# A change to a kernel

A Trainium2 kernel in raw Bass. Each change is traced through the code before it is run; then its result is given, and at the end why.

## The inputs

The reference program's inputs, by name, type and shape:

~~~text
r_dense_x: float32 [2048, 128]
ids: int32 [2048, 26]
tbl_0: float32 [1250, 128]
tbl_1: float32 [125000, 128]
tbl_2: float32 [1000, 128]
tbl_3: float32 [1000, 128]
tbl_4: float32 [12500, 128]
tbl_5: float32 [1250, 128]
tbl_6: float32 [12500, 128]
tbl_7: float32 [12500, 128]
tbl_8: float32 [1250, 128]
tbl_9: float32 [1250, 128]
tbl_10: float32 [12500, 128]
tbl_11: float32 [12500, 128]
tbl_12: float32 [1250, 128]
tbl_13: float32 [12500, 128]
tbl_14: float32 [1000, 128]
tbl_15: float32 [1000, 128]
tbl_16: float32 [12500, 128]
tbl_17: float32 [1000, 128]
tbl_18: float32 [12500, 128]
tbl_19: float32 [1250, 128]
tbl_20: float32 [1250, 128]
tbl_21: float32 [1250, 128]
tbl_22: float32 [1000, 128]
tbl_23: float32 [1000, 128]
tbl_24: float32 [1250, 128]
tbl_25: float32 [1000, 128]
W_top1: float32 [479, 512]
b_top1: float32 [512]
W_top2: float32 [512, 256]
b_top2: float32 [256]
W_top3: float32 [256, 1]
~~~

## The kernel

This version passes the check below.

~~~python
from contextlib import ExitStack
import numpy as np
import concourse.bass as bass
from concourse import mybir
F32 = mybir.dt.float32
F32R = mybir.dt.float32r
I32 = mybir.dt.int32
ALU = mybir.AluOpType
ACT = mybir.ActivationFunctionType
P = 128
D = 128
TABLES = 26
F = TABLES + 1
HID1, HID2 = 512, 256
HALF = 2 * P
TILES, HALVES = 16, 8
VROWS = 125
CHUNKS = [8] * 8 + [10] * 2
KEPT = len(CHUNKS)
CHUNK_AT = [sum(CHUNKS[:n]) for n in range(KEPT + 1)]
UNIT = 2
UNITS = CHUNK_AT[KEPT] // UNIT
HOTS = 10
PAIRS = KEPT // 2
IDS = 3
SIZES = sorted(set(CHUNKS))
ROW_NO_AT = {n: sum(SIZES[:i]) for i, n in enumerate(SIZES)}
GATHERED = TABLES - KEPT
GROUPS = [range(f, min(f + 4, GATHERED)) for f in range(0, GATHERED, 4)]
TURNS = len(GROUPS)
FEATS = 2
FPAD = 32
BATCH = 8
BATCHES = 4
WIDTH = 3
RECTS = [(3, 5), (6, 8), (9, 11), (12, 14), (15, 18), (18, 20), (21, 24), (24, 26), (1, 2)]
RECT_AT = [sum(x[1] for x in RECTS[:n]) for n in range(len(RECTS))]
ZP_CHUNKS = 4
PACK = 16 * len(RECTS)
OUTS = 7
def feat_turns():
    order = [("tile", 0, n) for n in range(TURNS)] + [("pair", 0, 0), ("pair", 0, 1)]
    for n in range(TURNS):
        order += [("tile", 1, n)]
        if n + 2 < PAIRS:
            order += [("pair", 0, n + 2)]
    order += [("pair", 1, 0), ("pair", 1, 1)]
    for t in range(2, TILES):
        h = t // 2
        if t % 2 == 0:
            order += [("tile", t, 0), ("pair", h, 2), ("tile", t, 1), ("pair", h, 3), ("tile", t, 2),
                      ("tile", t, 3), ("pair", h, 4)]
        else:
            order += [("tile", t, n) for n in range(TURNS)]
            if h + 1 < HALVES:
                order += [("pair", h + 1, 0), ("pair", h + 1, 1)]
    return {x: n for n, x in enumerate(order)}
def units_before(h, n):
    return UNITS * h + CHUNK_AT[n] // UNIT
FEAT_AT = feat_turns()
def bass_dlrm_tower(nc, dense_t, ids_gathered, ids_kept, gathered, kept, w1, b1, w2, b2, w3, out):
    with ExitStack() as ctx:
        def sb(name, shape, dt=F32):
            return ctx.enter_context(nc.sbuf_tensor(name, shape, dt))
        def lo(name, shape):
            at = (nc.sbuf_base + 31) // 32 * 32
            part = ctx.enter_context(nc.sbuf_tensor(name, shape, F32R, align_bytes=32))
            return part, nc.alloc_sbuf_tensor_at(f"{name}_before", shape, F32, offset=at)
        def pb(name, shape):
            return ctx.enter_context(nc.psum_tensor(name, shape, F32))
        def sem(name):
            return ctx.enter_context(nc.semaphore(name))
        ident = sb("ident", [P, P])
        row_int, row_no = sb("row_int", [P, sum(SIZES)], I32), sb("row_no", [P, sum(SIZES)])
        table_hi = sb("table_hi", [VROWS, CHUNK_AT[KEPT], D], F32R)
        table_lo, table = lo("table_lo", [VROWS, CHUNK_AT[KEPT], D])
        ids_now = sb("ids_now", [P, TILES, GATHERED], I32)
        rows = sb("rows", [P, GATHERED, D])
        ids_row = sb("ids_row", [P, IDS, 2, HALF], I32)
        hot = sb("hot", [P, HOTS, UNIT, HALF], F32R)
        dense = sb("dense", [P, HALF])
        feat = [sb(f"feat{i}", [P, P * FPAD]) for i in range(FEATS)]
        stage = sb("stage", [P, KEPT, P])
        z = sb("z", [P, TABLES, P])
        zp = [sb(f"zp{i}", [P, ZP_CHUNKS, HALF]) for i in range(2)]
        w1_sb = sb("w1_sb", [P, ZP_CHUNKS, HID1])
        w2_sb = sb("w2_sb", [P, HID1 // P, HID2])
        w3_sb = sb("w3_sb", [P, HID2 // P])
        b1_sb = sb("b1_sb", [P, HID1 // P])
        b2_sb = sb("b2_sb", [P, HID2 // P])
        hid1 = sb("hid1", [P, HID1 // P, HALF])
        hid2 = sb("hid2", [P, HID2 // P, HALF])
        y = sb("y", [1, HALF])
        ps_feat = [pb(f"ps_feat{i}", [P, 512]) for i in range(2)]
        ps_gram = [pb(f"ps_gram{i}", [P, BATCH, P]) for i in range(2)]
        ps_mlp = [pb(f"ps_mlp{i}", [P, 512]) for i in range(2)]
        constants_set = sem("constants_set")
        ident_ready = sem("ident_ready")
        row_no_ready = sem("row_no_ready")
        pads_ready = sem("pads_ready")
        weights_landed = sem("weights_landed")
        biases_landed = sem("biases_landed")
        table_landed = [sem(f"table_landed{n}") for n in range(KEPT)]
        hi_ready, lo_ready = sem("hi_ready"), sem("lo_ready")
        ids_landed = sem("ids_landed")
        rows_landed = [sem(f"rows_landed{n}") for n in range(TURNS)]
        ids_row_landed = [sem(f"ids_row_landed{i}") for i in range(IDS)]
        dense_landed, dense_put = sem("dense_landed"), sem("dense_put")
        hot_built, hot_free = sem("hot_built"), sem("hot_free")
        turned, emptied = sem("turned"), sem("emptied")
        unstaged = sem("unstaged")
        gram_done = sem("gram_done")
        z_by_act, z_by_dve = sem("z_by_act"), sem("z_by_dve")
        packed = [sem(f"packed{i}") for i in range(4)]
        packed_dense = [sem(f"packed_dense{i}") for i in range(2)]
        mlp_done, mlp_copied = sem("mlp_done"), sem("mlp_copied")
        y_written = sem("y_written")
        block = ctx.enter_context(nc.Block())
        def feature(t, first, stop):
            return feat[t % FEATS][:].rearrange("d (c j f) -> d f j c", j=4, f=FPAD)[:, first:stop, :, :]
        def by_group(x):
            return x.rearrange("d f (j c) -> d f j c", j=4)
        @block.sync
        def _(sp):
            def load_ids_row(h, p):
                at = PAIRS * h + p
                if at >= IDS:
                    sp.wait_ge(hot_built, units_before((at - IDS) // PAIRS, 2 * ((at - IDS) % PAIRS) + 2))
                sp.dma_start(ids_row[:, at % IDS, :, :],
                             ids_kept[2 * p:2 * p + 2, h * HALF:(h + 1) * HALF].partition_broadcast(P)
                             ).then_inc(ids_row_landed[at % IDS], 16)
            def load_table(n):
                sp.dma_start(table[:, CHUNK_AT[n]:CHUNK_AT[n + 1], :].rearrange("p c d -> p (c d)"),
                             kept[n].rearrange("(p c) d -> p (c d)", c=CHUNKS[n])).then_inc(table_landed[n], 16)
            def load_dense(h):
                if h > 0:
                    sp.wait_ge(dense_put, 2 * h)
                sp.dma_start(dense[:], dense_t[:, h * HALF:(h + 1) * HALF]).then_inc(dense_landed, 16)
            def pack(t):
                h = t // 2
                if t % 2 == 0:
                    if h >= 2:
                        sp.wait_ge(mlp_done, OUTS * (h - 2) + HID1 // P)
                    sp.dma_start(zp[h % 2][:, ZP_CHUNKS - 1, :], dense_t[:, h * HALF:(h + 1) * HALF]
                                 ).then_inc(packed_dense[h % 2], 16)
                sp.wait_ge(z_by_act, BATCHES * (t + 1))
                sp.wait_ge(z_by_dve, BATCHES * (t + 1))
                q = 32 * (t % 4)
                for (g, height), at in zip(RECTS, RECT_AT):
                    sp.dma_start(zp[h % 2][at:at + height, 0:WIDTH, P * (t % 2):P * (t % 2 + 1)],
                                 z[q:q + height, g - 1:g - 1 + WIDTH, :]).then_inc(packed[t % 4], 16)
            sp.dma_start(ids_now[:].rearrange("p t f -> p (t f)"), ids_gathered).then_inc(ids_landed, 16)
            for p in range(PAIRS):
                load_ids_row(0, p)
                load_table(2 * p)
                load_table(2 * p + 1)
            load_dense(0)
            sp.dma_start(w1_sb[:], w1).then_inc(weights_landed, 16)
            sp.dma_start(w2_sb[:], w2.rearrange("(k p) m -> p k m", p=P)).then_inc(weights_landed, 16)
            sp.dma_start(w3_sb[:], w3).then_inc(biases_landed, 16)
            sp.dma_start(b1_sb[:], b1).then_inc(biases_landed, 16)
            sp.dma_start(b2_sb[:], b2).then_inc(biases_landed, 16)
            for t in range(TILES + 2):
                h = t // 2
                if t % 2 == 0 and 0 < h < HALVES:
                    load_ids_row(h, 4)
                if t >= 2:
                    pack(t - 2)
                if t % 2 == 0 and h + 1 < HALVES:
                    load_ids_row(h + 1, 0)
                if t % 2 == 1 and h + 1 < HALVES:
                    for p in range(1, 4):
                        load_ids_row(h + 1, p)
                    load_dense(h + 1)
        @block.gpsimd
        def _(pool):
            for n in SIZES:
                nc.gpsimd.iota(row_int[:, ROW_NO_AT[n]:ROW_NO_AT[n] + n], [[1, n]], base=0, channel_multiplier=n
                               ).then_inc(row_no_ready, 1)
            pool.wait_ge(constants_set, 1)
            nc.gpsimd.affine_select(out=ident[:], in_=ident[:], compare_op=ALU.not_equal, fill=1.0, base=0,
                                    pattern=[[-1, P]], channel_multiplier=1).then_inc(ident_ready, 1)
            pool.wait_ge(ids_landed, 16)
            for t in range(TILES):
                for n, group in enumerate(GROUPS):
                    if t >= 1:
                        pool.wait_ge(turned, TURNS * (t - 1) + n + 1)
                    for f in group:
                        nc.gpsimd.indirect_dma_start(
                            rows[:, f, :], None, gathered[f],
                            bass.IndirectOffsetOnAxis(ap=ids_now[:, t, f:f + 1], axis=0),
                        ).then_inc(rows_landed[n], 16)
        @block.tensor
        def _(pe):
            def bank_free(at):
                if at >= 2:
                    pe.wait_ge(emptied, at - 1)
            def turn(t, n):
                if t >= TILES:
                    return
                at = FEAT_AT["tile", t, n]
                pe.wait_ge(rows_landed[n], 16 * len(GROUPS[n]) * (t + 1))
                bank_free(at)
                for k, f in enumerate(GROUPS[n]):
                    mm = nc.tensor.transpose(ps_feat[at % 2][:, k * P:(k + 1) * P], rows[:, f, :], ident[:])
                mm.then_inc(turned, 1)
            def look_up(h, p):
                if h >= HALVES:
                    return
                at = FEAT_AT["pair", h, p]
                bank_free(at)
                for k in range(2):
                    n = 2 * p + k
                    if h == 0:
                        pe.wait_ge(lo_ready, n + 1)
                    for i in range(CHUNKS[n] // UNIT):
                        u = units_before(h, n) + i
                        pe.wait_ge(hot_built, u + 1)
                        for c in range(UNIT):
                            ch = UNIT * i + c
                            for part in (table_hi, table_lo):
                                mm = nc.tensor.matmul(ps_feat[at % 2][:, k * HALF:(k + 1) * HALF],
                                                      part[:, CHUNK_AT[n] + ch, :], hot[0:VROWS, u % HOTS, c, :],
                                                      start=(ch == 0 and part is table_hi),
                                                      stop=(ch == CHUNKS[n] - 1 and part is table_lo))
                        mm.then_inc(hot_free, 1)
            def products(t, b):
                if t < 0 or t >= TILES:
                    return
                x = feat[t % FEATS]
                if b == 0:
                    pe.wait_ge(emptied, max(FEAT_AT["tile", t, TURNS - 1], FEAT_AT["pair", t // 2, PAIRS - 1]) + 1)
                    pe.wait_ge(dense_put, t + 1)
                    if t % 2 == 1:
                        pe.wait_ge(unstaged, t // 2 + 1)
                    if t < FEATS:
                        pe.wait_ge(pads_ready, FEATS)
                at = BATCHES * t + b
                if at >= 2:
                    pe.wait_ge(z_by_act, at - 1)
                    pe.wait_ge(z_by_dve, at - 1)
                for c in range(BATCH):
                    four = x[:, P * (BATCH * b + c):P * (BATCH * b + c + 1)]
                    mm = nc.tensor.matmul(ps_gram[at % 2][:, c, 0:4 * F], four,
                                          four.rearrange("d (j f) -> d j f", f=FPAD)[:, :, 0:F], start=True, stop=True)
                mm.then_inc(gram_done, 1)
            def layer1(h, n):
                if h < 0:
                    return
                at = OUTS * h + n
                if n == 0:
                    for t in (2 * h, 2 * h + 1):
                        pe.wait_ge(packed[t % 4], PACK * (t // 4 + 1))
                    pe.wait_ge(packed_dense[h % 2], 16 * (h // 2 + 1))
                    if h == 0:
                        pe.wait_ge(weights_landed, 16 * 2)
                if at >= 2:
                    pe.wait_ge(mlp_copied, at - 1)
                for c in range(ZP_CHUNKS):
                    mm = nc.tensor.matmul(ps_mlp[at % 2][:, 0:HALF], w1_sb[:, c, n * P:(n + 1) * P], zp[h % 2][:, c, :],
                                          start=(c == 0), stop=(c == ZP_CHUNKS - 1))
                mm.then_inc(mlp_done, 1)
            def layer2(h, n):
                if h < 0:
                    return
                at = OUTS * h + HID1 // P + n
                pe.wait_ge(mlp_copied, at - 1)
                for c in range(HID1 // P):
                    if n == 0:
                        pe.wait_ge(mlp_copied, OUTS * h + c + 1)
                    mm = nc.tensor.matmul(ps_mlp[at % 2][:, 0:HALF], w2_sb[:, c, n * P:(n + 1) * P], hid1[:, c, :],
                                          start=(c == 0), stop=(c == HID1 // P - 1))
                mm.then_inc(mlp_done, 1)
            def layer3(h):
                if h < 0:
                    return
                if h == 0:
                    pe.wait_ge(biases_landed, 16 * 3)
                at = OUTS * h + OUTS - 1
                pe.wait_ge(mlp_copied, at)
                for c in range(HID2 // P):
                    mm = nc.tensor.matmul(ps_mlp[at % 2][0:1, 0:HALF], w3_sb[:, c:c + 1], hid2[:, c, :],
                                          start=(c == 0), stop=(c == HID2 // P - 1))
                mm.then_inc(mlp_done, 1)
            def even(t):
                h = t // 2
                turn(t, 0)
                products(t - 1, 0)
                look_up(h, 2)
                turn(t, 1)
                products(t - 1, 1)
                look_up(h, 3)
                turn(t, 2)
                layer2(h - 3, 0)
                products(t - 1, 2)
                layer2(h - 3, 1)
                turn(t, 3)
                look_up(h, 4)
                products(t - 1, 3)
                layer3(h - 3)
            def odd(t):
                h = t // 2
                for b in range(BATCHES):
                    turn(t, b)
                    products(t - 1, b)
                    layer1(h - 2, b)
                look_up(h + 1, 0)
                look_up(h + 1, 1)
            pe.wait_ge(ident_ready, 1)
            for n in range(TURNS):
                turn(0, n)
            look_up(0, 0)
            look_up(0, 1)
            for n in range(TURNS):
                turn(1, n)
                if n + 2 < PAIRS:
                    look_up(0, n + 2)
            for b in range(BATCHES):
                products(0, b)
            look_up(1, 0)
            look_up(1, 1)
            for t in range(2, TILES, 2):
                even(t)
                odd(t + 1)
            late = HALVES - 3
            products(TILES - 1, 0)
            layer2(late, 0)
            products(TILES - 1, 1)
            layer2(late, 1)
            products(TILES - 1, 2)
            layer3(late)
            products(TILES - 1, 3)
            for h in (late + 1, late + 2):
                for n in range(HID1 // P):
                    layer1(h, n)
                layer2(h, 0)
                layer2(h, 1)
                layer3(h)
        def copy_products(eng, copy, js, done, t, b):
            if t < 0 or t >= TILES:
                return
            at = BATCHES * t + b
            eng.wait_ge(gram_done, at + 1)
            if t >= 4 and b == 0:
                eng.wait_ge(packed[t % 4], PACK * (t // 4))
            q = 32 * (t % 4)
            for j in js:
                op = copy(z[q:q + 32, :, 32 * j + BATCH * b:32 * j + BATCH * (b + 1)],
                          ps_gram[at % 2][32 * j:32 * (j + 1), :, F * j + 1:F * (j + 1)].rearrange("p c g -> p g c"))
            op.then_inc(done, 1)
        @block.scalar
        def _(act):
            copy = nc.scalar.copy
            def empty_turn(t, n):
                if t >= TILES:
                    return
                at = FEAT_AT["tile", t, n]
                act.wait_ge(turned, TURNS * t + n + 1)
                if t >= FEATS and n == 0:
                    act.wait_ge(gram_done, BATCHES * (t - FEATS + 1))
                group = GROUPS[n]
                copy(feature(t, group.start, group.stop),
                     by_group(ps_feat[at % 2][:, 0:P * len(group)].rearrange("d (f s) -> d f s", s=P))
                     ).then_inc(emptied, 1)
            def empty_pair(h, p):
                if h >= HALVES:
                    return
                at = FEAT_AT["pair", h, p]
                act.wait_ge(hot_free, units_before(h, 2 * p + 2))
                two = ps_feat[at % 2][:].rearrange("d (f s) -> d f s", s=HALF)
                if p == 0 and h >= 1:
                    act.wait_ge(gram_done, BATCHES * (2 * h - 1))
                copy(feature(2 * h, GATHERED + 2 * p, GATHERED + 2 * p + 2), by_group(two[:, :, 0:P]))
                if p == 0 and h >= 1:
                    act.wait_ge(unstaged, h)
                copy(stage[:, 2 * p:2 * p + 2, :], two[:, :, P:HALF]).then_inc(emptied, 1)
            def take(t, b):
                copy_products(act, copy, (2, 3), z_by_act, t, b)
            def result1(h, n):
                if h < 0:
                    return
                at = OUTS * h + n
                if n == 0 and h == 0:
                    act.wait_ge(biases_landed, 16 * 3)
                act.wait_ge(mlp_done, at + 1)
                nc.scalar.activation(hid1[:, n, :], ps_mlp[at % 2][:, 0:HALF], ACT.Relu,
                                     bias=b1_sb[:, n:n + 1]).then_inc(mlp_copied, 1)
            def result2(h, n):
                if h < 0:
                    return
                at = OUTS * h + HID1 // P + n
                act.wait_ge(mlp_done, at + 1)
                nc.scalar.activation(hid2[:, n, :], ps_mlp[at % 2][:, 0:HALF], ACT.Relu,
                                     bias=b2_sb[:, n:n + 1]).then_inc(mlp_copied, 1)
            def store_y(h):
                if h < 0:
                    return
                at = OUTS * h + OUTS - 1
                act.wait_ge(mlp_done, at + 1)
                if h > 0:
                    act.wait_ge(y_written, 16 * h)
                copy(y[:], ps_mlp[at % 2][0:1, 0:HALF]).then_inc(mlp_copied, 1)
                act.wait_ge(mlp_copied, at + 1)
                act.dma_start(out[h * HALF:(h + 1) * HALF, :].rearrange("b o -> o b"), y[:]).then_inc(y_written, 16)
            def even(t):
                h = t // 2
                empty_turn(t, 0)
                take(t - 1, 0)
                empty_pair(h, 2)
                empty_turn(t, 1)
                take(t - 1, 1)
                empty_pair(h, 3)
                empty_turn(t, 2)
                result2(h - 3, 0)
                take(t - 1, 2)
                result2(h - 3, 1)
                empty_turn(t, 3)
                empty_pair(h, 4)
                take(t - 1, 3)
                store_y(h - 3)
            def odd(t):
                h = t // 2
                for b in range(BATCHES):
                    empty_turn(t, b)
                    take(t - 1, b)
                    result1(h - 2, b)
                empty_pair(h + 1, 0)
                empty_pair(h + 1, 1)
            def split_table(n):
                act.wait_ge(table_landed[n], 16)
                chunks = slice(CHUNK_AT[n], CHUNK_AT[n + 1])
                copy(table_hi[:, chunks, :], table[:, chunks, :]).then_inc(hi_ready, 1)
            for n in range(TURNS):
                empty_turn(0, n)
                split_table(n)
            empty_pair(0, 0)
            split_table(4)
            split_table(5)
            empty_pair(0, 1)
            for n in range(TURNS):
                empty_turn(1, n)
                if n < 2:
                    split_table(6 + 2 * n)
                    split_table(7 + 2 * n)
                if n + 2 < PAIRS:
                    empty_pair(0, n + 2)
            for b in range(BATCHES):
                take(0, b)
            empty_pair(1, 0)
            empty_pair(1, 1)
            for t in range(2, TILES, 2):
                even(t)
                odd(t + 1)
            late = HALVES - 3
            take(TILES - 1, 0)
            result2(late, 0)
            take(TILES - 1, 1)
            result2(late, 1)
            take(TILES - 1, 2)
            store_y(late)
            take(TILES - 1, 3)
            for h in (late + 1, late + 2):
                for n in range(HID1 // P):
                    result1(h, n)
                result2(h, 0)
                result2(h, 1)
                store_y(h)
            act.wait_ge(y_written, 16 * HALVES)
        @block.vector
        def _(dve):
            copy = nc.vector.tensor_copy
            def build(h, p):
                if h >= HALVES:
                    return
                at = PAIRS * h + p
                dve.wait_ge(ids_row_landed[at % IDS], 16 * (at // IDS + 1))
                for n in (2 * p, 2 * p + 1):
                    no = ROW_NO_AT[CHUNKS[n]]
                    for i in range(CHUNKS[n] // UNIT):
                        u = units_before(h, n) + i
                        if u >= HOTS:
                            dve.wait_ge(hot_free, u - HOTS + 1)
                        for c in range(UNIT):
                            op = nc.vector.tensor_scalar(hot[0:VROWS, u % HOTS, c, :], ids_row[0:VROWS, at % IDS, n % 2, :],
                                                         row_no[0:VROWS, no + UNIT * i + c:no + UNIT * i + c + 1], None,
                                                         ALU.is_equal)
                        op.then_inc(hot_built, 1)
            def put_dense(t):
                if t >= TILES:
                    return
                dve.wait_ge(dense_landed, 16 * (t // 2 + 1))
                if t >= FEATS:
                    dve.wait_ge(gram_done, BATCHES * (t - FEATS + 1))
                copy(feature(t, TABLES, F)[:, 0, :, :],
                     dense[:, P * (t % 2):P * (t % 2 + 1)].rearrange("d (j c) -> d j c", j=4)).then_inc(dense_put, 1)
            def unstage(t):
                dve.wait_ge(emptied, FEAT_AT["pair", t // 2, PAIRS - 1] + 1)
                if t >= FEATS:
                    dve.wait_ge(gram_done, BATCHES * (t - FEATS + 1))
                copy(feature(t, GATHERED, TABLES), by_group(stage[:])).then_inc(unstaged, 1)
            def take(t, b):
                copy_products(dve, copy, (0, 1), z_by_dve, t, b)
            def even(t):
                h = t // 2
                build(h, 2)
                take(t - 1, 0)
                build(h, 3)
                take(t - 1, 1)
                put_dense(t)
                build(h, 4)
                take(t - 1, 2)
                take(t - 1, 3)
                build(h + 1, 0)
            def odd(t):
                h = t // 2
                unstage(t)
                put_dense(t)
                for b in range(BATCHES):
                    take(t - 1, b)
                build(h + 1, 1)
            def split_table(n):
                dve.wait_ge(hi_ready, n + 1)
                chunks = slice(CHUNK_AT[n], CHUNK_AT[n + 1])
                nc.vector.tensor_tensor(table_lo[:, chunks, :], table[:, chunks, :], table_hi[:, chunks, :].bitcast(F32),
                                        ALU.subtract).then_inc(lo_ready, 1)
            nc.vector.memset(ident[:], 0.0).then_inc(constants_set, 1)
            for i in range(FEATS):
                nc.vector.memset(feat[i][:].rearrange("d (s f) -> d s f", f=FPAD)[:, :, F:FPAD], 0.0
                                 ).then_inc(pads_ready, 1)
            dve.wait_ge(row_no_ready, len(SIZES))
            copy(row_no[:], row_int[:]).then_inc(row_no_ready, 1)
            dve.wait_ge(row_no_ready, len(SIZES) + 1)
            for p in range(PAIRS):
                build(0, p)
                split_table(2 * p)
                split_table(2 * p + 1)
            put_dense(0)
            build(1, 0)
            odd(1)
            for t in range(2, TILES, 2):
                even(t)
                odd(t + 1)
            for b in range(BATCHES):
                take(TILES - 1, b)
def lay_out_w1(w1, order):
    w = np.zeros((P, ZP_CHUNKS, w1.shape[1]), w1.dtype)
    i, j = np.triu_indices(F, k=1)
    row = np.full((F, F), -1)
    row[i, j] = row[j, i] = np.arange(len(i))
    done = set()
    for (first, height), at in zip(RECTS, RECT_AT):
        for c in range(WIDTH):
            g = first + c
            if g in done:
                continue
            done.add(g)
            n = min(g, height)
            w[at:at + n, c] = w1[row[order[:n], order[g]]]
    w[:, ZP_CHUNKS - 1] = w1[len(i):]
    return w
def kernel(**inputs):
    import concourse.bacc as bacc
    from concourse.bass_utils import run_bass_kernel_spmd
    x = {k: np.asarray(v) for k, v in inputs.items()}
    tables = [x[f"tbl_{f}"] for f in range(TABLES)]
    kept = sorted(range(TABLES), key=lambda f: len(tables[f]))[:KEPT]
    gathered = [f for f in range(TABLES) if f not in kept]
    order = np.array(gathered + kept + [TABLES])
    arrays = {"in_dense_t": np.ascontiguousarray(x["r_dense_x"].T)}
    arrays["in_ids_gathered"] = np.ascontiguousarray(
        x["ids"][:, gathered].reshape(TILES, P, GATHERED).transpose(1, 0, 2).reshape(P, TILES * GATHERED))
    arrays["in_ids_kept"] = np.ascontiguousarray(x["ids"][:, kept].T)
    for f in range(TABLES):
        arrays[f"in_tbl_{f}"] = tables[f]
    arrays["in_w1"] = lay_out_w1(x["W_top1"], order)
    arrays["in_b1"] = np.ascontiguousarray(x["b_top1"].reshape(-1, P).T)
    arrays["in_w2"] = x["W_top2"]
    arrays["in_b2"] = np.ascontiguousarray(x["b_top2"].reshape(-1, P).T)
    arrays["in_w3"] = np.ascontiguousarray(x["W_top3"].reshape(-1, P).T)
    nc = bacc.Bacc("TRN2", target_bir_lowering=False, num_devices=1)
    aps = {k: nc.dram_tensor(k, a.shape, mybir.dt.from_np(a.dtype), kind="ExternalInput").ap()
           for k, a in arrays.items()}
    out = nc.dram_tensor("out_y", (x["ids"].shape[0], 1), F32, kind="ExternalOutput").ap()
    bass_dlrm_tower(nc, aps["in_dense_t"], aps["in_ids_gathered"], aps["in_ids_kept"],
                    [aps[f"in_tbl_{f}"] for f in gathered], [aps[f"in_tbl_{f}"] for f in kept],
                    aps["in_w1"], aps["in_b1"], aps["in_w2"], aps["in_b2"], aps["in_w3"], out)
    r = run_bass_kernel_spmd(nc, [arrays], core_ids=[0])
    return r.results[0]["out_y"]
~~~

## The check

Each version is built for the chip and then run in the instruction-level simulator with its race detector on. The run must end, and the outputs must be finite and agree with the reference within bounds. A version can fail by a data race, a semaphore race, a deadlock, NaN or inf, wrong values, a read of memory that it has not written, or a refusal by the build. The simulator fills memory that was never written with NaN and refuses most reads of bytes that still belong to an earlier tile.

## Change 1, to the kernel above

~~~diff
--- before.py
+++ after.py
@@ -20,9 +20,9 @@
 CHUNK_AT = [sum(CHUNKS[:n]) for n in range(KEPT + 1)]
 UNIT = 2
 UNITS = CHUNK_AT[KEPT] // UNIT
-HOTS = 10
-PAIRS = KEPT // 2
-IDS = 3
+HOTS = 4
+QUAD = 4 * P
+IDS = 4
 SIZES = sorted(set(CHUNKS))
 ROW_NO_AT = {n: sum(SIZES[:i]) for i, n in enumerate(SIZES)}
 GATHERED = TABLES - KEPT
@@ -39,24 +39,22 @@
 PACK = 16 * len(RECTS)
 OUTS = 7
 def feat_turns():
-    order = [("tile", 0, n) for n in range(TURNS)] + [("pair", 0, 0), ("pair", 0, 1)]
-    for n in range(TURNS):
-        order += [("tile", 1, n)]
-        if n + 2 < PAIRS:
-            order += [("pair", 0, n + 2)]
-    order += [("pair", 1, 0), ("pair", 1, 1)]
+    order = [("tile", 0, n) for n in range(TURNS)]
+    for n in range(KEPT):
+        order += [("table", 0, n)]
+        if n < TURNS:
+            order += [("tile", 1, n)]
     for t in range(2, TILES):
-        h = t // 2
-        if t % 2 == 0:
-            order += [("tile", t, 0), ("pair", h, 2), ("tile", t, 1), ("pair", h, 3), ("tile", t, 2),
-                      ("tile", t, 3), ("pair", h, 4)]
+        if t % 4 == 0:
+            for n in range(KEPT):
+                order += [("table", t // 4, n)]
+                if n < TURNS:
+                    order += [("tile", t, n)]
         else:
             order += [("tile", t, n) for n in range(TURNS)]
-            if h + 1 < HALVES:
-                order += [("pair", h + 1, 0), ("pair", h + 1, 1)]
     return {x: n for n, x in enumerate(order)}
-def units_before(h, n):
-    return UNITS * h + CHUNK_AT[n] // UNIT
+def units_before(q, n):
+    return UNITS * q + CHUNK_AT[n] // UNIT
 FEAT_AT = feat_turns()
 def bass_dlrm_tower(nc, dense_t, ids_gathered, ids_kept, gathered, kept, w1, b1, w2, b2, w3, out):
     with ExitStack() as ctx:
@@ -76,11 +74,11 @@
         table_lo, table = lo("table_lo", [VROWS, CHUNK_AT[KEPT], D])
         ids_now = sb("ids_now", [P, TILES, GATHERED], I32)
         rows = sb("rows", [P, GATHERED, D])
-        ids_row = sb("ids_row", [P, IDS, 2, HALF], I32)
-        hot = sb("hot", [P, HOTS, UNIT, HALF], F32R)
+        ids_row = sb("ids_row", [P, IDS, QUAD], I32)
+        hot = sb("hot", [P, HOTS, UNIT, QUAD], F32R)
         dense = sb("dense", [P, HALF])
         feat = [sb(f"feat{i}", [P, P * FPAD]) for i in range(FEATS)]
-        stage = sb("stage", [P, KEPT, P])
+        stage = sb("stage", [P, 3, KEPT, P])
         z = sb("z", [P, TABLES, P])
         zp = [sb(f"zp{i}", [P, ZP_CHUNKS, HALF]) for i in range(2)]
         w1_sb = sb("w1_sb", [P, ZP_CHUNKS, HID1])
@@ -122,12 +120,14 @@
             return x.rearrange("d f (j c) -> d f j c", j=4)
         @block.sync
         def _(sp):
-            def load_ids_row(h, p):
-                at = PAIRS * h + p
+            def load_ids_row(q, n):
+                if q >= TILES // 4:
+                    return
+                at = KEPT * q + n
                 if at >= IDS:
-                    sp.wait_ge(hot_built, units_before((at - IDS) // PAIRS, 2 * ((at - IDS) % PAIRS) + 2))
-                sp.dma_start(ids_row[:, at % IDS, :, :],
-                             ids_kept[2 * p:2 * p + 2, h * HALF:(h + 1) * HALF].partition_broadcast(P)
+                    sp.wait_ge(hot_built, units_before((at - IDS) // KEPT, (at - IDS) % KEPT + 1))
+                sp.dma_start(ids_row[:, at % IDS, :],
+                             ids_kept[n:n + 1, q * QUAD:(q + 1) * QUAD].rearrange("o s -> (o s)").partition_broadcast(P)
                              ).then_inc(ids_row_landed[at % IDS], 16)
             def load_table(n):
                 sp.dma_start(table[:, CHUNK_AT[n]:CHUNK_AT[n + 1], :].rearrange("p c d -> p (c d)"),
@@ -150,28 +150,35 @@
                     sp.dma_start(zp[h % 2][at:at + height, 0:WIDTH, P * (t % 2):P * (t % 2 + 1)],
                                  z[q:q + height, g - 1:g - 1 + WIDTH, :]).then_inc(packed[t % 4], 16)
             sp.dma_start(ids_now[:].rearrange("p t f -> p (t f)"), ids_gathered).then_inc(ids_landed, 16)
-            for p in range(PAIRS):
-                load_ids_row(0, p)
-                load_table(2 * p)
-                load_table(2 * p + 1)
+            for n in range(KEPT):
+                load_ids_row(0, n)
+                load_table(n)
             load_dense(0)
             sp.dma_start(w1_sb[:], w1).then_inc(weights_landed, 16)
             sp.dma_start(w2_sb[:], w2.rearrange("(k p) m -> p k m", p=P)).then_inc(weights_landed, 16)
             sp.dma_start(w3_sb[:], w3).then_inc(biases_landed, 16)
             sp.dma_start(b1_sb[:], b1).then_inc(biases_landed, 16)
             sp.dma_start(b2_sb[:], b2).then_inc(biases_landed, 16)
-            for t in range(TILES + 2):
-                h = t // 2
-                if t % 2 == 0 and 0 < h < HALVES:
-                    load_ids_row(h, 4)
-                if t >= 2:
-                    pack(t - 2)
-                if t % 2 == 0 and h + 1 < HALVES:
-                    load_ids_row(h + 1, 0)
-                if t % 2 == 1 and h + 1 < HALVES:
-                    for p in range(1, 4):
-                        load_ids_row(h + 1, p)
-                    load_dense(h + 1)
+            load_dense(1)
+            for n in range(IDS):
+                load_ids_row(1, n)
+            pack(0)
+            pack(1)
+            for q in range(1, TILES // 4):
+                load_dense(2 * q)
+                for n in range(IDS, 7):
+                    load_ids_row(q, n)
+                pack(4 * q - 2)
+                for n in range(7, KEPT):
+                    load_ids_row(q, n)
+                pack(4 * q - 1)
+                load_dense(2 * q + 1)
+                for n in range(IDS):
+                    load_ids_row(q + 1, n)
+                pack(4 * q)
+                pack(4 * q + 1)
+            pack(TILES - 2)
+            pack(TILES - 1)
         @block.gpsimd
         def _(pool):
             for n in SIZES:
@@ -204,35 +211,31 @@
                 for k, f in enumerate(GROUPS[n]):
                     mm = nc.tensor.transpose(ps_feat[at % 2][:, k * P:(k + 1) * P], rows[:, f, :], ident[:])
                 mm.then_inc(turned, 1)
-            def look_up(h, p):
-                if h >= HALVES:
-                    return
-                at = FEAT_AT["pair", h, p]
+            def look_up(q, n):
+                at = FEAT_AT["table", q, n]
                 bank_free(at)
-                for k in range(2):
-                    n = 2 * p + k
-                    if h == 0:
-                        pe.wait_ge(lo_ready, n + 1)
-                    for i in range(CHUNKS[n] // UNIT):
-                        u = units_before(h, n) + i
-                        pe.wait_ge(hot_built, u + 1)
-                        for c in range(UNIT):
-                            ch = UNIT * i + c
-                            for part in (table_hi, table_lo):
-                                mm = nc.tensor.matmul(ps_feat[at % 2][:, k * HALF:(k + 1) * HALF],
-                                                      part[:, CHUNK_AT[n] + ch, :], hot[0:VROWS, u % HOTS, c, :],
-                                                      start=(ch == 0 and part is table_hi),
-                                                      stop=(ch == CHUNKS[n] - 1 and part is table_lo))
-                        mm.then_inc(hot_free, 1)
+                if q == 0:
+                    pe.wait_ge(lo_ready, n + 1)
+                for i in range(CHUNKS[n] // UNIT):
+                    u = units_before(q, n) + i
+                    pe.wait_ge(hot_built, u + 1)
+                    for c in range(UNIT):
+                        ch = UNIT * i + c
+                        for part in (table_hi, table_lo):
+                            mm = nc.tensor.matmul(ps_feat[at % 2][:], part[:, CHUNK_AT[n] + ch, :],
+                                                  hot[0:VROWS, u % HOTS, c, :],
+                                                  start=(ch == 0 and part is table_hi),
+                                                  stop=(ch == CHUNKS[n] - 1 and part is table_lo))
+                    mm.then_inc(hot_free, 1)
             def products(t, b):
                 if t < 0 or t >= TILES:
                     return
                 x = feat[t % FEATS]
                 if b == 0:
-                    pe.wait_ge(emptied, max(FEAT_AT["tile", t, TURNS - 1], FEAT_AT["pair", t // 2, PAIRS - 1]) + 1)
+                    pe.wait_ge(emptied, max(FEAT_AT["tile", t, TURNS - 1], FEAT_AT["table", t // 4, KEPT - 1]) + 1)
                     pe.wait_ge(dense_put, t + 1)
-                    if t % 2 == 1:
-                        pe.wait_ge(unstaged, t // 2 + 1)
+                    if t % 4 > 0:
+                        pe.wait_ge(unstaged, t // 4 * 3 + t % 4)
                     if t < FEATS:
                         pe.wait_ge(pads_ready, FEATS)
                 at = BATCHES * t + b
@@ -282,55 +285,65 @@
                     mm = nc.tensor.matmul(ps_mlp[at % 2][0:1, 0:HALF], w3_sb[:, c:c + 1], hid2[:, c, :],
                                           start=(c == 0), stop=(c == HID2 // P - 1))
                 mm.then_inc(mlp_done, 1)
-            def even(t):
-                h = t // 2
-                turn(t, 0)
-                products(t - 1, 0)
-                look_up(h, 2)
-                turn(t, 1)
-                products(t - 1, 1)
-                look_up(h, 3)
-                turn(t, 2)
-                layer2(h - 3, 0)
-                products(t - 1, 2)
-                layer2(h - 3, 1)
-                turn(t, 3)
-                look_up(h, 4)
-                products(t - 1, 3)
-                layer3(h - 3)
-            def odd(t):
-                h = t // 2
-                for b in range(BATCHES):
-                    turn(t, b)
-                    products(t - 1, b)
-                    layer1(h - 2, b)
-                look_up(h + 1, 0)
-                look_up(h + 1, 1)
             pe.wait_ge(ident_ready, 1)
             for n in range(TURNS):
                 turn(0, n)
-            look_up(0, 0)
-            look_up(0, 1)
-            for n in range(TURNS):
-                turn(1, n)
-                if n + 2 < PAIRS:
-                    look_up(0, n + 2)
+            for n in range(KEPT):
+                look_up(0, n)
+                if n < TURNS:
+                    turn(1, n)
             for b in range(BATCHES):
                 products(0, b)
-            look_up(1, 0)
-            look_up(1, 1)
-            for t in range(2, TILES, 2):
-                even(t)
-                odd(t + 1)
-            late = HALVES - 3
-            products(TILES - 1, 0)
-            layer2(late, 0)
-            products(TILES - 1, 1)
-            layer2(late, 1)
-            products(TILES - 1, 2)
-            layer3(late)
-            products(TILES - 1, 3)
-            for h in (late + 1, late + 2):
+            for b in range(BATCHES):
+                turn(2, b)
+                products(1, b)
+            for q in range(1, TILES // 4):
+                for b in range(BATCHES):
+                    turn(4 * q - 1, b)
+                    products(4 * q - 2, b)
+                    if b == 1:
+                        layer2(2 * q - 3, 0)
+                    elif b == 2:
+                        layer2(2 * q - 3, 1)
+                layer3(2 * q - 3)
+                for n in range(5):
+                    look_up(q, n)
+                    if n < TURNS:
+                        turn(4 * q, n)
+                for b in range(BATCHES):
+                    products(4 * q - 1, b)
+                    look_up(q, 5 + b)
+                look_up(q, 9)
+                for b in range(BATCHES):
+                    turn(4 * q + 1, b)
+                    products(4 * q, b)
+                    layer1(2 * q - 2, b)
+                turn(4 * q + 2, 0)
+                products(4 * q + 1, 0)
+                layer2(2 * q - 2, 0)
+                layer2(2 * q - 2, 1)
+                turn(4 * q + 2, 1)
+                products(4 * q + 1, 1)
+                layer3(2 * q - 2)
+                layer1(2 * q - 1, 0)
+                turn(4 * q + 2, 2)
+                products(4 * q + 1, 2)
+                layer1(2 * q - 1, 1)
+                turn(4 * q + 2, 3)
+                products(4 * q + 1, 3)
+                layer1(2 * q - 1, 2)
+                layer1(2 * q - 1, 3)
+            for b in range(BATCHES):
+                turn(TILES - 1, b)
+                products(TILES - 2, b)
+                if b == 1:
+                    layer2(HALVES - 3, 0)
+                elif b == 2:
+                    layer2(HALVES - 3, 1)
+            layer3(HALVES - 3)
+            for b in range(BATCHES):
+                products(TILES - 1, b)
+            for h in (HALVES - 2, HALVES - 1):
                 for n in range(HID1 // P):
                     layer1(h, n)
                 layer2(h, 0)
@@ -362,18 +375,16 @@
                 copy(feature(t, group.start, group.stop),
                      by_group(ps_feat[at % 2][:, 0:P * len(group)].rearrange("d (f s) -> d f s", s=P))
                      ).then_inc(emptied, 1)
-            def empty_pair(h, p):
-                if h >= HALVES:
-                    return
-                at = FEAT_AT["pair", h, p]
-                act.wait_ge(hot_free, units_before(h, 2 * p + 2))
-                two = ps_feat[at % 2][:].rearrange("d (f s) -> d f s", s=HALF)
-                if p == 0 and h >= 1:
-                    act.wait_ge(gram_done, BATCHES * (2 * h - 1))
-                copy(feature(2 * h, GATHERED + 2 * p, GATHERED + 2 * p + 2), by_group(two[:, :, 0:P]))
-                if p == 0 and h >= 1:
-                    act.wait_ge(unstaged, h)
-                copy(stage[:, 2 * p:2 * p + 2, :], two[:, :, P:HALF]).then_inc(emptied, 1)
+            def empty_table(q, n):
+                at = FEAT_AT["table", q, n]
+                act.wait_ge(hot_free, units_before(q, n + 1))
+                if n == 0 and q > 0:
+                    act.wait_ge(gram_done, BATCHES * (4 * q - 1))
+                copy(feature(4 * q, GATHERED + n, GATHERED + n + 1),
+                     by_group(ps_feat[at % 2][:, 0:P].rearrange("d (f s) -> d f s", f=1)))
+                if n == 0 and q > 0:
+                    act.wait_ge(unstaged, 3 * q)
+                copy(stage[:, :, n, :], ps_feat[at % 2][:, P:QUAD].rearrange("d (r s) -> d r s", r=3)).then_inc(emptied, 1)
             def take(t, b):
                 copy_products(act, copy, (2, 3), z_by_act, t, b)
             def result1(h, n):
@@ -402,30 +413,6 @@
                 copy(y[:], ps_mlp[at % 2][0:1, 0:HALF]).then_inc(mlp_copied, 1)
                 act.wait_ge(mlp_copied, at + 1)
                 act.dma_start(out[h * HALF:(h + 1) * HALF, :].rearrange("b o -> o b"), y[:]).then_inc(y_written, 16)
-            def even(t):
-                h = t // 2
-                empty_turn(t, 0)
-                take(t - 1, 0)
-                empty_pair(h, 2)
-                empty_turn(t, 1)
-                take(t - 1, 1)
-                empty_pair(h, 3)
-                empty_turn(t, 2)
-                result2(h - 3, 0)
-                take(t - 1, 2)
-                result2(h - 3, 1)
-                empty_turn(t, 3)
-                empty_pair(h, 4)
-                take(t - 1, 3)
-                store_y(h - 3)
-            def odd(t):
-                h = t // 2
-                for b in range(BATCHES):
-                    empty_turn(t, b)
-                    take(t - 1, b)
-                    result1(h - 2, b)
-                empty_pair(h + 1, 0)
-                empty_pair(h + 1, 1)
             def split_table(n):
                 act.wait_ge(table_landed[n], 16)
                 chunks = slice(CHUNK_AT[n], CHUNK_AT[n + 1])
@@ -433,33 +420,64 @@
             for n in range(TURNS):
                 empty_turn(0, n)
                 split_table(n)
-            empty_pair(0, 0)
-            split_table(4)
-            split_table(5)
-            empty_pair(0, 1)
-            for n in range(TURNS):
-                empty_turn(1, n)
-                if n < 2:
-                    split_table(6 + 2 * n)
-                    split_table(7 + 2 * n)
-                if n + 2 < PAIRS:
-                    empty_pair(0, n + 2)
+            for n in range(KEPT):
+                empty_table(0, n)
+                if n + TURNS < KEPT:
+                    split_table(n + TURNS)
+                if n < TURNS:
+                    empty_turn(1, n)
             for b in range(BATCHES):
                 take(0, b)
-            empty_pair(1, 0)
-            empty_pair(1, 1)
-            for t in range(2, TILES, 2):
-                even(t)
-                odd(t + 1)
-            late = HALVES - 3
-            take(TILES - 1, 0)
-            result2(late, 0)
-            take(TILES - 1, 1)
-            result2(late, 1)
-            take(TILES - 1, 2)
-            store_y(late)
-            take(TILES - 1, 3)
-            for h in (late + 1, late + 2):
+            for b in range(BATCHES):
+                empty_turn(2, b)
+                take(1, b)
+            for q in range(1, TILES // 4):
+                for b in range(BATCHES):
+                    empty_turn(4 * q - 1, b)
+                    take(4 * q - 2, b)
+                    if b == 1:
+                        result2(2 * q - 3, 0)
+                    elif b == 2:
+                        result2(2 * q - 3, 1)
+                store_y(2 * q - 3)
+                for n in range(5):
+                    empty_table(q, n)
+                    if n < TURNS:
+                        empty_turn(4 * q, n)
+                for b in range(BATCHES):
+                    take(4 * q - 1, b)
+                    empty_table(q, 5 + b)
+                empty_table(q, 9)
+                for b in range(BATCHES):
+                    empty_turn(4 * q + 1, b)
+                    take(4 * q, b)
+                    result1(2 * q - 2, b)
+                empty_turn(4 * q + 2, 0)
+                take(4 * q + 1, 0)
+                result2(2 * q - 2, 0)
+                result2(2 * q - 2, 1)
+                empty_turn(4 * q + 2, 1)
+                take(4 * q + 1, 1)
+                store_y(2 * q - 2)
+                result1(2 * q - 1, 0)
+                empty_turn(4 * q + 2, 2)
+                take(4 * q + 1, 2)
+                result1(2 * q - 1, 1)
+                empty_turn(4 * q + 2, 3)
+                take(4 * q + 1, 3)
+                result1(2 * q - 1, 2)
+                result1(2 * q - 1, 3)
+            for b in range(BATCHES):
+                empty_turn(TILES - 1, b)
+                take(TILES - 2, b)
+                if b == 1:
+                    result2(HALVES - 3, 0)
+                elif b == 2:
+                    result2(HALVES - 3, 1)
+            store_y(HALVES - 3)
+            for b in range(BATCHES):
+                take(TILES - 1, b)
+            for h in (HALVES - 2, HALVES - 1):
                 for n in range(HID1 // P):
                     result1(h, n)
                 result2(h, 0)
@@ -469,22 +487,21 @@
         @block.vector
         def _(dve):
             copy = nc.vector.tensor_copy
-            def build(h, p):
-                if h >= HALVES:
-                    return
-                at = PAIRS * h + p
+            def build(q, n):
+                if q >= TILES // 4:
+                    return
+                at = KEPT * q + n
                 dve.wait_ge(ids_row_landed[at % IDS], 16 * (at // IDS + 1))
-                for n in (2 * p, 2 * p + 1):
-                    no = ROW_NO_AT[CHUNKS[n]]
-                    for i in range(CHUNKS[n] // UNIT):
-                        u = units_before(h, n) + i
-                        if u >= HOTS:
-                            dve.wait_ge(hot_free, u - HOTS + 1)
-                        for c in range(UNIT):
-                            op = nc.vector.tensor_scalar(hot[0:VROWS, u % HOTS, c, :], ids_row[0:VROWS, at % IDS, n % 2, :],
-                                                         row_no[0:VROWS, no + UNIT * i + c:no + UNIT * i + c + 1], None,
-                                                         ALU.is_equal)
-                        op.then_inc(hot_built, 1)
+                no = ROW_NO_AT[CHUNKS[n]]
+                for i in range(CHUNKS[n] // UNIT):
+                    u = units_before(q, n) + i
+                    if u >= HOTS:
+                        dve.wait_ge(hot_free, u - HOTS + 1)
+                    for c in range(UNIT):
+                        op = nc.vector.tensor_scalar(hot[0:VROWS, u % HOTS, c, :], ids_row[0:VROWS, at % IDS, :],
+                                                     row_no[0:VROWS, no + UNIT * i + c:no + UNIT * i + c + 1], None,
+                                                     ALU.is_equal)
+                    op.then_inc(hot_built, 1)
             def put_dense(t):
                 if t >= TILES:
                     return
@@ -494,30 +511,12 @@
                 copy(feature(t, TABLES, F)[:, 0, :, :],
                      dense[:, P * (t % 2):P * (t % 2 + 1)].rearrange("d (j c) -> d j c", j=4)).then_inc(dense_put, 1)
             def unstage(t):
-                dve.wait_ge(emptied, FEAT_AT["pair", t // 2, PAIRS - 1] + 1)
+                dve.wait_ge(emptied, FEAT_AT["table", t // 4, KEPT - 1] + 1)
                 if t >= FEATS:
                     dve.wait_ge(gram_done, BATCHES * (t - FEATS + 1))
-                copy(feature(t, GATHERED, TABLES), by_group(stage[:])).then_inc(unstaged, 1)
+                copy(feature(t, GATHERED, TABLES), by_group(stage[:, t % 4 - 1, :, :])).then_inc(unstaged, 1)
             def take(t, b):
                 copy_products(dve, copy, (0, 1), z_by_dve, t, b)
-            def even(t):
-                h = t // 2
-                build(h, 2)
-                take(t - 1, 0)
-                build(h, 3)
-                take(t - 1, 1)
-                put_dense(t)
-                build(h, 4)
-                take(t - 1, 2)
-                take(t - 1, 3)
-                build(h + 1, 0)
-            def odd(t):
-                h = t // 2
-                unstage(t)
-                put_dense(t)
-                for b in range(BATCHES):
-                    take(t - 1, b)
-                build(h + 1, 1)
             def split_table(n):
                 dve.wait_ge(hi_ready, n + 1)
                 chunks = slice(CHUNK_AT[n], CHUNK_AT[n + 1])
@@ -530,16 +529,49 @@
             dve.wait_ge(row_no_ready, len(SIZES))
             copy(row_no[:], row_int[:]).then_inc(row_no_ready, 1)
             dve.wait_ge(row_no_ready, len(SIZES) + 1)
-            for p in range(PAIRS):
-                build(0, p)
-                split_table(2 * p)
-                split_table(2 * p + 1)
+            build(0, 0)
+            split_table(0)
+            for n in range(1, KEPT):
+                if CHUNKS[n] > HOTS * UNIT:
+                    split_table(n)
+                    build(0, n)
+                else:
+                    build(0, n)
+                    split_table(n)
             put_dense(0)
-            build(1, 0)
-            odd(1)
-            for t in range(2, TILES, 2):
-                even(t)
-                odd(t + 1)
+            put_dense(1)
+            unstage(1)
+            for b in range(BATCHES):
+                take(0, b)
+            put_dense(2)
+            unstage(2)
+            for b in range(BATCHES):
+                take(1, b)
+            for q in range(1, TILES // 4):
+                put_dense(4 * q - 1)
+                unstage(4 * q - 1)
+                build(q, 0)
+                for b in range(BATCHES):
+                    take(4 * q - 2, b)
+                for n in range(1, 5):
+                    build(q, n)
+                put_dense(4 * q)
+                build(q, 5)
+                for b in range(BATCHES):
+                    take(4 * q - 1, b)
+                    build(q, 6 + b)
+                put_dense(4 * q + 1)
+                unstage(4 * q + 1)
+                for b in range(BATCHES):
+                    take(4 * q, b)
+                put_dense(4 * q + 2)
+                unstage(4 * q + 2)
+                for b in range(BATCHES):
+                    take(4 * q + 1, b)
+            put_dense(TILES - 1)
+            unstage(TILES - 1)
+            for b in range(BATCHES):
+                take(TILES - 2, b)
             for b in range(BATCHES):
                 take(TILES - 1, b)
 def lay_out_w1(w1, order):
~~~

### Trace

1. The diff in order.
 - Constants: `HOTS` 10 to 4, `QUAD` = 512, `IDS` 3 to 4, `PAIRS` removed.
 - `feat_turns` and `units_before`: bank turns per table and quad.
 - Buffers: `ids_row`, `hot` and `stage` reshaped.
 - SP: `load_ids_row` per table, new order of loads and packs.
 - PE: `look_up` fills one whole `ps_feat` bank; new `products` waits; new loop.
 - ACT: `empty_table` replaces `empty_pair`; new loop.
 - DVE: `build`, `unstage`, prologue and loop.

2. SBUF, bytes per partition. ident 512, row tiles 144, table_hi and table_lo 86016, ids_now 1024, rows 8192, ids_row 8192, hot 16384, dense 1024, feat 32768, stage 15360, z 13312, zp 8192, w1 8192, w2 4096, small weights 32, hid1 4096, hid2 2048, y 1024. The sum is 210608. The Trainium skill's SBUF page gives about 208 KiB, leaving about 2,200; rounding a few small tensors to 32 bytes costs about 120. PSUM stays at 2 + 4 + 2 = 8 banks. It fits.

3. Bank turns. `FEAT_AT`: tile 0 is 0..3, then table(0,0)=4, tile(1,0)=5, and so on to table(0,9)=17; tile 2 is 18..21, tile 3 is 22..25, table(1,0)=26. PE issues turn(0,*), look_up(0,n) with turn(1,n), turn(2,*), turn(3,*), look_up(1,0..4) interleaved with turn(4,0..3), then 5..9: the same order. ACT repeats it. The tail is turn(15,*). `emptied` therefore equals the index plus one, and `bank_free` waits for the bank's previous user.

4. Operands. The matmul writes 512 fp32 columns, exactly one bank, with one start per table. `hot[0:VROWS, u % HOTS, c, :]` is [125,512]. `ps_feat[..., P:QUAD]` as [128,3,128] matches `stage[:, :, n, :]`; `f=1` gives [128,1,4,32], matching the feature slice. The id row `ids_kept[n:n+1, ...]` merges a size-1 dimension and broadcasts to [128,512], which suits `ids_row[:, at % IDS, :]`. Merging a length-one dimension needs no contiguity between rows.

5. Does the four-slot `hot` ring lock up at the start? build(0,0) makes units 0..3 without a wait, then split(0) raises lo_ready to 1. build(0,1) unit 4 needs hot_free 1, which look_up(0,0) gives. Table 8 has five units, 32..36; unit 36 needs hot_free 33, from look_up(0,8), which needs lo_ready 9. The code takes `if CHUNKS[n] > HOTS * UNIT: split_table(n)` first, since 10 > 8. Table 9 likewise: unit 41 needs hot_free 38 and lo_ready 10. ACT makes hi(8) after empty_table(0,4), whose units were built before. That question closes on the split-first branch.

6. Id rows. Loading `at` waits for all units of table `at - 4`, and `ids_row_landed[at % 4]` is awaited at 16*(at//4+1): at=10 uses slot 2 at 48, after at=2 and at=6. No two DMAs are in flight on one such semaphore. In the prologue load_ids(0,9) needs build(0,5), whose prior split(4) needs table 4, already issued.

7. SP against DVE in q=1. load_dense(1) waits dense_put 2; put_dense(0) and put_dense(1) precede any need for half 1. load_ids(1,0..3) need builds of tables 6..9, complete. load_dense(2) waits dense_put 4, reached by put_dense(3). load_ids(1,4..6) need build(1,0..2); pack(2) needs take(2,*), already ahead of build(1,1). load_ids(1,7..9) need build(1,3..5), while build(1,5) needs only row 5. load_dense(3) waits dense_put 6, reached by put_dense(5) before put_dense(6) wants it. load_ids(2,0..3) are issued before pack(4), which may block on mlp_done 4. At q=2, load_dense(4) waits 8; at q=3, load_dense(7) waits 14 and serves put_dense(14) and put_dense(15).

8. PE against DVE where products and lookups interleave, q=1. build(1,5) needs units of table 4 freed; look_up(1,4) precedes products(3,0). DVE then does take(3,0), build 6; take(3,1), build 7; take(3,2), build 8; take(3,3), build 9. Build 8's fifth unit needs the first unit of look_up(1,8), which PE reaches after products(3,3). products(3,3) is at=15 and needs z_by_dve 14, given by take(3,1). It does not need take(3,3). look_up(1,9) needs build 9 after take(3,3), and products(3,3) is already done. No cycle.

9. Reuse of `feat` and `stage`. empty_table(1,0) waits gram_done 12, the end of products(2), the last reader of feat0. It waits unstaged 3 before writing stage, so tiles 1, 2, 3 have been copied out. unstage(5) waits emptied through table(1,9) and gram_done 16. products(5) needs unstaged 4, products(15) needs 12: twelve unstage calls exist. put_dense(2) and empty_turn(2,0) both wait gram_done 4. Each rewrite follows the final reader.

10. MLP and z. PE order: layer1(0), layer2(0), layer3(0), layer1(1) in q=1; layer2(1) opens q=2; q=3 ends with layer1(5); the tail runs layer2(5), layer3(5), halves 6 and 7. ACT matches. pack(4) waits mlp_done 4, pack(6) waits 11, both reached earlier on PE without those packs. layer1(1,0) waits mlp_copied 6 and layer1(1,1) waits 7 from store_y(0), which ACT issues beforehand. take(4,0) waits packed[0] 144; take(8,0) waits 288, pack(4) and not anything later. `zp` and `z` slots are guarded.

11. Order of risks: the SBUF sum is tight by about 2,200 bytes but fits. The riskiest new access is the three-tile `stage` overwrite, closed by `act.wait_ge(unstaged, 3 * q)`; the shortened hot ring is closed by splitting first for the ten-chunk tables. The arithmetic per table keeps its hi and lo sums. The forecast is that it passes.

Verdict before the run: it passes the check (chance of passing: 90 in 100).

### Result

The version passed the check. It also gave the right result on a Trainium2 chip.

## Why change 1 passed

A near version deadlocked:

~~~text
DeadlockException: Deadlock detected!
simulate(): machine quiescent with 20 timeline(s) still parked — deadlock:
  core 0 I-1414: parked on SemWait { wait: SyncWait { sync_type: semaphore, id: 117, ant_name: Some("lo_ready"), wait_mode: sem_ge_imm, wait_value: Some(9), wait_reg: None }, receive_overhead_ns: 12 }
  core 0 I-3527: parked on SemWait { wait: SyncWait { sync_type: semaphore, id: 130, ant_name: Some("hot_free"), wait_mode: sem_ge_imm, wait_value: Some(37), wait_reg: None }, receive_overhead_ns: 8 }
[cut]
~~~

From that version to this one:

~~~diff
--- before.py
+++ after.py
@@ -531,8 +531,12 @@
             dve.wait_ge(row_no_ready, len(SIZES) + 1)
             build(0, 0)
-            for n in range(KEPT):
-                split_table(n)
-                if n + 1 < KEPT:
-                    build(0, n + 1)
+            split_table(0)
+            for n in range(1, KEPT):
+                if CHUNKS[n] > HOTS * UNIT:
+                    split_table(n)
+                    build(0, n)
+                else:
+                    build(0, n)
+                    split_table(n)
             put_dense(0)
             put_dense(1)
~~~

The four-slot `hot` ring is the weak point: a table's lookup starts only after `pe.wait_ge(lo_ready, n + 1)`, while `build` stops at `dve.wait_ge(hot_free, u - HOTS + 1)`. Table 8 has ten chunks, so its units are 32 to 36, and unit 36 needs `hot_free` 33, the first release of `look_up(0, 8)`. That lookup needs `lo_ready` 9, which only `split_table(8)` gives.

The near version issued `build(0, 8)` before `split_table(8)` on the same in-order queue, closing the cycle. Its message shows a wait for `lo_ready` 9, the PE at table 8, and one for `hot_free` 37, which is `empty_table(0, 8)` on ScalarE. The DVE wait, likely `hot_free` 33, lies in the cut part.

`if CHUNKS[n] > HOTS * UNIT:` is 10 > 8 for tables 8 and 9, so their splits go first. Eight-chunk tables fill exactly four slots and need only earlier tables' releases. The kernel before the change was protected by `HOTS = 10`: its last pair has ten units, and unit 41 needs only `hot_free` 32, releases of tables 0 to 7. The rule comes from the code: what releases a ring slot must not depend on a later instruction of the blocked queue.

The trace in hindsight. Step 5 decided it: it found the ring cycle for tables 8 and 9, with `hot_free` 33 and 38 against `lo_ready` 9 and 10, and closed it on the split-first branch. The recount gives the same 210608 bytes, leaving about 2,200 of about 212,800, the same turn indices, and the same waits in steps 7 to 10. Step 4's broadcast operand and step 2's padding rested partly on builder behaviour that is not printed; the pass settles that the build accepts both. The chip run gave the right result.

To carry over. When a change shrinks a ring of slots, compare the units of the largest item with the slot count, and check that whatever the first release waits on is issued before the build that overruns the ring on the same queue.
